# A first hand-synchronised Bass kernel for the three-layer compressed interaction network: layer products on VectorE, contractions on TensorE, evacuation on ScalarE, chunk loops with running semaphore counts

A Trainium2 kernel in raw Bass, reviewed for correctness before it was run.

## The reference

~~~python
import numpy as np
import jax
import jax.numpy as jnp
def _softmax(x, axis=-1):
    return jax.nn.softmax(x, axis=axis)
def _gelu(x):
    return jax.nn.gelu(x, approximate=True)
def _silu(x):
    return jax.nn.silu(x)
def _sigmoid(x):
    return jax.nn.sigmoid(x)
def _layernorm(x, axis=-1, eps=1e-05):
    m = jnp.mean(x, axis=axis, keepdims=True)
    v = jnp.var(x, axis=axis, keepdims=True)
    return (x - m) / jnp.sqrt(v + eps)
def _scatter_add(tgt, idx, src, axis=0):
    return tgt.at[idx].add(src)
def _segment_sum(src, seg, n):
    return jax.ops.segment_sum(src, seg, n)
kernel_name = 'mk_rec_standalone_d1_rec_r8_cb001e'
def setup_inputs(seed: int=0):
    np.random.seed(seed)
    _w = jnp.asarray
    def _rec_inputs():
        import jax
        import jax.numpy as jnp
        _rk = jax.random.key(seed)
        r_inputs = -0.000849101 + 1.0004 * jax.random.normal(jax.random.fold_in(_rk, 1), (512, 39, 16), jnp.float32)
        return r_inputs
    r_inputs = _rec_inputs()
    def _L0_rec_setup():
        import jax, jax.numpy as jnp
        import numpy as np
        B, F0, D = (256, 39, 16)
        LAYER_SIZES = [128, 128, 128]
        key = jax.random.key(seed)
        ks = jax.random.split(key, 1 + 2 * len(LAYER_SIZES))
        inputs = jax.random.normal(ks[0], (B, F0, D), dtype=jnp.float32)
        out = {'inputs': inputs}
        field_nums = [F0]
        for i, size in enumerate(LAYER_SIZES):
            fk = field_nums[-1]
            fan_in = F0 * fk
            scale = np.sqrt(2.0 / (fan_in + size)).astype(np.float32)
            out[f'w{i}'] = jax.random.normal(ks[1 + 2 * i], (F0, fk, size), dtype=jnp.float32) * scale
            out[f'b{i}'] = jnp.zeros((size,), dtype=jnp.float32)
            field_nums.append(size // 2)
        return out
    _L0_rec_all = _L0_rec_setup()
    _L0_rec_in = {k: v for k, v in _L0_rec_all.items() if k in ('w0', 'w1', 'w2', 'b0', 'b1', 'b2')}
    del _L0_rec_all
    return {'r_inputs': r_inputs, 'L0_rec_w0': _L0_rec_in['w0'], 'L0_rec_w1': _L0_rec_in['w1'], 'L0_rec_w2': _L0_rec_in['w2'], 'L0_rec_b0': _L0_rec_in['b0'], 'L0_rec_b1': _L0_rec_in['b1'], 'L0_rec_b2': _L0_rec_in['b2']}
def reference(r_inputs, L0_rec_w0, L0_rec_w1, L0_rec_w2, L0_rec_b0, L0_rec_b1, L0_rec_b2):
    import jax
    import jax.numpy as jnp
    def _L0_rec_ref(inputs, w0, w1, w2, b0, b1, b2):
        import jax, jax.numpy as jnp
        import numpy as np
        B, F0, D = (256, 39, 16)
        LAYER_SIZES = [128, 128, 128]
        x0 = inputs
        xk = inputs
        params = [(w0, b0), (w1, b1), (w2, b2)]
        n_layers = len(params)
        direct = []
        for idx, (W, b) in enumerate(params):
            z = jnp.einsum('bhd,bkd,hks->bsd', x0, xk, W) + b[None, :, None]
            z = jax.nn.relu(z)
            if idx != n_layers - 1:
                half = z.shape[1] // 2
                xk = z[:, :half, :]
                direct.append(z[:, half:, :])
            else:
                direct.append(z)
        logit = jnp.sum(jnp.concatenate(direct, axis=1), axis=-1)
        return logit
    y = _L0_rec_ref(r_inputs, L0_rec_w0, L0_rec_w1, L0_rec_w2, L0_rec_b0, L0_rec_b1, L0_rec_b2)
    return y
_drawn_inputs = setup_inputs
def setup_inputs(seed=0):
    import zlib
    import numpy as np
    out = dict(_drawn_inputs(seed))
    spreads = {'L0_rec_b0': (0.0, 0.1), 'L0_rec_b1': (0.0, 0.1), 'L0_rec_b2': (0.0, 0.1)}
    factors = {}
    for name, (base, spread) in spreads.items():
        noise = np.random.default_rng([zlib.crc32(name.encode()), seed]).standard_normal(out[name].shape)
        drawn = base * np.exp(spread * noise) if base else spread * noise
        out[name] = jnp.asarray(drawn.astype(out[name].dtype))
    for name, factor in factors.items():
        out[name] = (out[name] * factor).astype(out[name].dtype)
    return out
~~~

## The kernel

A first version; none has passed the check yet.

The kernel computes the three interaction layers for 16 chunks of 32 examples, with 512 columns per chunk. VectorE forms field products into a four-slot ring, TensorE contracts them with the weights into one PSUM bank per layer, and ScalarE applies bias and ReLU and copies the hidden maps to both partition halves. Layer 0 uses symmetry: 20 cyclic shifts of the 39 fields, with `w0[i,j] + w0[j,i]` summed on chip, replace all 1521 pairs. Layer 0 of the next chunk runs between layers 1 and 2 of the current one, so that the engines stay busy while maps are evacuated.

~~~python
import concourse.bass as bass
from concourse import mybir
from contextlib import ExitStack
FIELDS = 39
DIM = 16
BATCH = 512
OUT = 128
HALF = OUT // 2
COLS = 512
EXAMPLES = COLS // DIM
CHUNKS = BATCH * DIM // COLS
SHIFTS = FIELDS // 2 + 1
GROUP = 3
ROWS0 = GROUP * FIELDS
TILES0 = -(-SHIFTS // GROUP)
LAST0 = (SHIFTS - GROUP * (TILES0 - 1)) * FIELDS
TILES = (FIELDS + 1) // 2
RING = 4
def cin_kernel(nc, x0, w0a, w0b, w1, w2, b0, b1, b2, out):
    fp32 = mybir.dt.float32
    ALU = mybir.AluOpType
    ACT = mybir.ActivationFunctionType
    AX = mybir.AxisListType
    ctx = ExitStack()
    with ctx:
        def sb(name, shape):
            return ctx.enter_context(nc.sbuf_tensor(name, shape, fp32))
        def pb(name, shape):
            return ctx.enter_context(nc.psum_tensor(name, shape, fp32))
        def sem(name):
            return ctx.enter_context(nc.semaphore(name))
        w0_sb = sb("w0_sb", [128, TILES0, OUT])
        w0t_sb = sb("w0t_sb", [128, TILES0, OUT])
        w1_sb = sb("w1_sb", [128, TILES, OUT])
        w2_sb = sb("w2_sb", [128, TILES, OUT])
        bias = sb("bias", [128, 3])
        field_copies = sb("field_copies", [128, 2, COLS])
        field_shifts = sb("field_shifts", [128, 2, TILES0, COLS])
        field_spread = sb("field_spread", [128, 2, TILES, COLS])
        products = sb("products", [128, RING, 2, COLS])
        maps1 = sb("maps1", [128, COLS])
        maps2 = sb("maps2", [128, COLS])
        direct = sb("direct", [128, 2, COLS])
        last = sb("last", [128, COLS])
        sums = sb("sums", [128, 2, BATCH])
        z0 = pb("z0", [128, COLS])
        z1 = pb("z1", [128, COLS])
        z2 = pb("z2", [128, COLS])
        w0_loaded = sem("w0_loaded")
        w1_loaded = sem("w1_loaded")
        w2_loaded = sem("w2_loaded")
        bias_loaded = sem("bias_loaded")
        fields_loaded = [sem("fields_loaded0"), sem("fields_loaded1")]
        spread_loaded = [[sem(f"spread_loaded{p}{q}") for q in range(2)] for p in range(2)]
        w0_summed = sem("w0_summed")
        products_ready = sem("products_ready")
        products_used = sem("products_used")
        z0_evacuated = sem("z0_evacuated")
        z1_evacuated = sem("z1_evacuated")
        z2_evacuated = sem("z2_evacuated")
        direct_summed = sem("direct_summed")
        last_summed = sem("last_summed")
        stored = sem("stored")
        PAIRS0 = (TILES0 + 1) // 2
        PAIRS = TILES // 2
        PER_ROUND = PAIRS0 + 2 * PAIRS
        assert PAIRS0 % RING == 0 and PER_ROUND % RING == 0
        def at_layer1(c):
            return PAIRS0 + PER_ROUND * c
        def at_layer0(c):
            return at_layer1(c - 1) + PAIRS
        def at_layer2(c):
            return at_layer1(c) + PAIRS + PAIRS0
        SLOT1, SLOT0, SLOT2 = 0, PAIRS % RING, (PAIRS + PAIRS0) % RING
        def chunk(i, d):
            return 2 * i + d, d % 2, i + d // 2 + 1
        block = ctx.enter_context(nc.Block())
        @block.sync
        def _(sp):
            def load_fields(c, par):
                for g in range(GROUP):
                    sp.dma_start(field_copies[g * FIELDS:(g + 1) * FIELDS, par, :],
                                 x0[c, 0:FIELDS, :]).then_inc(fields_loaded[par], 16)
                for g in range(GROUP):
                    n = TILES0 if g < SHIFTS - GROUP * (TILES0 - 1) else TILES0 - 1
                    base = x0[c, g:g + FIELDS, :]
                    src = bass.AP(tensor=base.tensor, offset=base.offset,
                                  ap=[[COLS, FIELDS], [GROUP * COLS, n], [1, COLS]])
                    sp.dma_start(field_shifts[g * FIELDS:(g + 1) * FIELDS, par, 0:n, :],
                                 src).then_inc(fields_loaded[par], 16)
            def load_spread(c, par, q):
                lo, hi = ((0, TILES // 2), (TILES // 2, TILES))[q]
                for half in range(2):
                    n = hi - lo
                    base = x0[c, 2 * lo + half:2 * lo + half + 1, :]
                    src = bass.AP(tensor=base.tensor, offset=base.offset,
                                  ap=[[0, HALF], [2 * COLS, n], [1, COLS]])
                    sp.dma_start(field_spread[half * HALF:(half + 1) * HALF, par, lo:lo + n, :],
                                 src).then_inc(spread_loaded[par][q], 16)
            load_fields(0, 0)
            load_spread(0, 0, 0)
            load_spread(0, 0, 1)
            load_fields(1, 1)
            load_spread(1, 1, 0)
            load_spread(1, 1, 1)
            sp.wait_ge(products_ready, PAIRS0)
            load_fields(2, 0)
            def refill(c, par, more_fields=True):
                if more_fields:
                    sp.wait_ge(products_ready, at_layer0(c + 1) + PAIRS0)
                    load_fields(c + 3, 1 - par)
                sp.wait_ge(products_ready, at_layer2(c) + PAIRS // 2)
                load_spread(c + 2, par, 0)
                sp.wait_ge(products_ready, at_layer2(c) + PAIRS)
                load_spread(c + 2, par, 1)
            with sp.Fori(0, CHUNKS // 2 - 2) as i:
                refill(2 * i, 0)
                refill(2 * i + 1, 1)
            refill(CHUNKS - 4, 0)
            refill(CHUNKS - 3, 1, more_fields=False)
            sp.wait_ge(direct_summed, CHUNKS)
            sp.dma_start(out[0:OUT, :], sums[:, 0, :]).then_inc(stored, 16)
            sp.wait_ge(last_summed, CHUNKS)
            sp.dma_start(out[OUT:2 * OUT, :], sums[:, 1, :]).then_inc(stored, 16)
            sp.wait_ge(stored, 32)
        @block.vector
        def _(dve):
            def multiply0(c, par, use, base, slot, first=False):
                dve.wait_ge(fields_loaded[par], use * 2 * GROUP * 16)
                for k in range(PAIRS0):
                    if not first:
                        dve.wait_ge(products_used, base + k - RING + 1)
                    t, n = 2 * k, min(2, TILES0 - 2 * k)
                    rows = ROWS0 if t + n < TILES0 else LAST0
                    copies = field_copies[0:rows, par, :].unsqueeze(1).to_broadcast([rows, n, COLS])
                    nc.vector.tensor_tensor(products[0:rows, (slot + k) % RING, 0:n, :],
                                            field_shifts[0:rows, par, t:t + n, :], copies,
                                            ALU.mult).then_inc(products_ready, 1)
            def multiply(par, use, maps, base, slot, ks, wait_spread):
                for k in ks:
                    if wait_spread and k in (0, PAIRS // 2):
                        dve.wait_ge(spread_loaded[par][k // (PAIRS // 2)], use * 32)
                    dve.wait_ge(products_used, base + k - RING + 1)
                    s = (slot + k) % RING
                    nc.vector.tensor_tensor(products[:, s, :, :], field_spread[:, par, 2 * k:2 * k + 2, :],
                                            maps[:, :].unsqueeze(1).to_broadcast([128, 2, COLS]),
                                            ALU.mult).then_inc(products_ready, 1)
            def sum_direct(c, par):
                dve.wait_ge(z0_evacuated, 3 * c + 3)
                dve.wait_ge(z1_evacuated, 3 * c + 3)
                nc.vector.tensor_reduce(sums[:, 0, bass.ds(c * EXAMPLES, EXAMPLES)],
                                        direct[:, par, :].rearrange("p (b d) -> p b d", d=DIM),
                                        AX.X, ALU.add).then_inc(direct_summed, 1)
            def sum_last(c):
                dve.wait_ge(z2_evacuated, c + 1)
                nc.vector.tensor_reduce(sums[:, 1, bass.ds(c * EXAMPLES, EXAMPLES)],
                                        last[:, :].rearrange("p (b d) -> p b d", d=DIM),
                                        AX.X, ALU.add).then_inc(last_summed, 1)
            def round(i, d, first=False, more=True):
                c, par, use = chunk(i, d)
                early, late = range(0, PAIRS // 2), range(PAIRS // 2, PAIRS)
                dve.wait_ge(z0_evacuated, 3 * c + 2)
                multiply(par, use, maps1, at_layer1(c), SLOT1, early, True)
                if not first:
                    sum_last(c - 1)
                multiply(par, use, maps1, at_layer1(c), SLOT1, late, True)
                if more:
                    multiply0(*chunk(i, d + 1), at_layer0(c + 1), SLOT0)
                at2 = at_layer2(c) if more else at_layer0(c + 1)
                slot2 = SLOT2 if more else SLOT0
                dve.wait_ge(z1_evacuated, 3 * c + 2)
                multiply(par, use, maps2, at2, slot2, early, False)
                sum_direct(c, par)
                multiply(par, use, maps2, at2, slot2, late, False)
            dve.wait_ge(w0_loaded, 32)
            nc.vector.tensor_tensor(w0_sb[0:ROWS0, :, :], w0_sb[0:ROWS0, :, :], w0t_sb[0:ROWS0, :, :],
                                    ALU.add).then_inc(w0_summed, 1)
            multiply0(0, 0, 1, 0, 0, first=True)
            round(0, 0, first=True)
            with dve.Fori(0, CHUNKS // 2 - 1) as i:
                round(i, 1)
                round(i, 2)
            round(CHUNKS // 2 - 1, 1, more=False)
            sum_last(CHUNKS - 1)
        @block.tensor
        def _(pe):
            def contract(z, weights, tiles, short, base, slot):
                for t in range(tiles):
                    k, j = t // 2, t % 2
                    if j == 0:
                        pe.wait_ge(products_ready, base + k + 1)
                    rows = short if t == tiles - 1 else ROWS0 if tiles == TILES0 else 128
                    mm = nc.tensor.matmul(z[:, :], weights[0:rows, t, :], products[0:rows, (slot + k) % RING, j, :],
                                          start=(t == 0), stop=(t == tiles - 1))
                    if j == 1 or t == tiles - 1:
                        mm.then_inc(products_used, 1)
            def round(i, d, first=False, more=True):
                c, _, _ = chunk(i, d)
                if not first:
                    pe.wait_ge(z1_evacuated, 3 * c)
                contract(z1, w1_sb, TILES, HALF, at_layer1(c), SLOT1)
                if more:
                    pe.wait_ge(z0_evacuated, 3 * c + 3)
                    contract(z0, w0_sb, TILES0, LAST0, at_layer0(c + 1), SLOT0)
                if first:
                    pe.wait_ge(w2_loaded, 32)
                else:
                    pe.wait_ge(z2_evacuated, c)
                contract(z2, w2_sb, TILES, HALF, at_layer2(c) if more else at_layer0(c + 1),
                         SLOT2 if more else SLOT0)
            pe.wait_ge(w0_summed, 1)
            contract(z0, w0_sb, TILES0, LAST0, 0, 0)
            pe.wait_ge(w1_loaded, 32)
            round(0, 0, first=True)
            with pe.Fori(0, CHUNKS // 2 - 1) as i:
                round(i, 1)
                round(i, 2)
            round(CHUNKS // 2 - 1, 1, more=False)
        @block.scalar
        def _(act):
            for half_w, w_sb in ((w0a, w0_sb), (w0b, w0t_sb)):
                act.dma_start(w_sb[0:ROWS0, :, :], half_w).then_inc(w0_loaded, 16)
            for n, b in enumerate((b0, b1, b2)):
                act.dma_start(bias[:, n:n + 1], b).then_inc(bias_loaded, 16)
            for w, w_sb, w_loaded in ((w1, w1_sb, w1_loaded), (w2, w2_sb, w2_loaded)):
                whole = (TILES - 1) * 128
                act.dma_start(w_sb[:, 0:TILES - 1, :],
                              w[0:whole, :].rearrange("(t p) s -> p t s", p=128)).then_inc(w_loaded, 16)
                act.dma_start(w_sb[0:HALF, TILES - 1, :], w[whole:whole + HALF, :]).then_inc(w_loaded, 16)
            def spread_maps(z, layer, maps, direct_out, evacuated):
                for half in range(2):
                    nc.scalar.activation(maps[half * HALF:(half + 1) * HALF, :], z[0:HALF, :], ACT.Relu,
                                         bias=bias[0:HALF, layer:layer + 1]).then_inc(evacuated, 1)
                nc.scalar.activation(direct_out, z[HALF:OUT, :], ACT.Relu,
                                     bias=bias[HALF:OUT, layer:layer + 1]).then_inc(evacuated, 1)
            def round(i, d, first=False, more=True):
                c, par, _ = chunk(i, d)
                act.wait_ge(products_used, at_layer1(c) + PAIRS)
                spread_maps(z1, 1, maps2, direct[HALF:OUT, par, :], z1_evacuated)
                if more:
                    act.wait_ge(products_used, at_layer0(c + 1) + PAIRS0)
                    if not first:
                        act.wait_ge(direct_summed, c)
                    spread_maps(z0, 0, maps1, direct[0:HALF, 1 - par, :], z0_evacuated)
                at2 = at_layer2(c) if more else at_layer0(c + 1)
                act.wait_ge(products_used, at2 + PAIRS)
                if not first:
                    act.wait_ge(last_summed, c)
                nc.scalar.activation(last[:, :], z2[:, :], ACT.Relu,
                                     bias=bias[:, 2:3]).then_inc(z2_evacuated, 1)
            act.wait_ge(bias_loaded, 48)
            act.wait_ge(products_used, PAIRS0)
            spread_maps(z0, 0, maps1, direct[0:HALF, 0, :], z0_evacuated)
            round(0, 0, first=True)
            with act.Fori(0, CHUNKS // 2 - 1) as i:
                round(i, 1)
                round(i, 2)
            round(CHUNKS // 2 - 1, 1, more=False)
def kernel(r_inputs, L0_rec_w0, L0_rec_w1, L0_rec_w2, L0_rec_b0, L0_rec_b1, L0_rec_b2):
    import numpy as np
    import concourse.bacc as bacc
    from concourse import mybir as mb
    from concourse.bass_utils import run_bass_kernel_spmd
    x = np.asarray(r_inputs).reshape(CHUNKS, EXAMPLES, FIELDS, DIM).transpose(0, 2, 1, 3)
    x = x.reshape(CHUNKS, FIELDS, COLS)
    w0 = np.asarray(L0_rec_w0)
    w0a = np.zeros((GROUP, FIELDS, TILES0, OUT), w0.dtype)
    w0b = np.zeros((GROUP, FIELDS, TILES0, OUT), w0.dtype)
    i = np.arange(FIELDS)
    for shift in range(SHIFTS):
        t, g = divmod(shift, GROUP)
        j = (i + shift) % FIELDS
        w0a[g, :, t] = w0[i, j]
        if shift:
            w0b[g, :, t] = w0[j, i]
    arrays = {
        "x0": np.concatenate([x, x], axis=1),
        "w0a": w0a.reshape(ROWS0, TILES0, OUT),
        "w0b": w0b.reshape(ROWS0, TILES0, OUT),
        "w1": np.asarray(L0_rec_w1).reshape(FIELDS * HALF, OUT),
        "w2": np.asarray(L0_rec_w2).reshape(FIELDS * HALF, OUT),
        "b0": np.asarray(L0_rec_b0).reshape(OUT, 1),
        "b1": np.asarray(L0_rec_b1).reshape(OUT, 1),
        "b2": np.asarray(L0_rec_b2).reshape(OUT, 1),
    }
    nc = bacc.Bacc("TRN2", target_bir_lowering=False, num_devices=1)
    args = []
    for name, a in arrays.items():
        arrays[name] = np.ascontiguousarray(a)
        args.append(nc.dram_tensor(name, a.shape, mb.dt.from_np(a.dtype), kind="ExternalInput").ap())
    args.append(nc.dram_tensor("out", (2 * OUT, BATCH), mb.dt.float32, kind="ExternalOutput").ap())
    cin_kernel(nc, *args)
    r = run_bass_kernel_spmd(nc, [arrays], core_ids=[0])
    return np.ascontiguousarray(r.results[0]["out"].T)
~~~

## The check

The check is the build for the chip, then a run in the instruction-level simulator with its race detector on. The run must end, and the outputs must be finite and agree with the reference within bounds. The ways it can end:

A. it passes
B. a data race: two accesses to the same memory (SBUF, PSUM or DRAM) that nothing orders, a PSUM bank conflict among them
C. a semaphore race: a wait that different increments can meet, or an increment or clear that is not ordered with a wait and can change what the wait sees
D. deadlock or hang: instructions wait on each other for ever, whether the build finds the cycle, the simulator stops, or the run times out
E. NaN or inf turns up in an output or on the way
F. wrong values: finite, but they differ from the reference by more than the check allows
G. a read of memory that was never written or still holds another tile's data, or an access out of bounds
H. the build refuses the kernel: no space, an operand or instruction that the hardware rules do not allow, or a check of the builder such as low-precision accumulation
I. the chip stops the program with an error

## The review, before the run

**Constants.** `TILES0` = 7, `LAST0` = 78, `TILES` = 20, `PAIRS0` = 4, `PAIRS` = 10, `PER_ROUND` = 24, `CHUNKS` = 16. SBUF comes to about 173,000 bytes per partition, which fits. `z0`, `z1` and `z2` are one 2 KiB bank each.

**Product ring.** `at_layer1(c)` = 24c+4, `at_layer0(c+1)` = 24c+14, `at_layer2(c)` = 24c+18, and the round ends at 24c+28 = `at_layer1(c+1)`. Modulo 4 these give slots 0, 2, 2, matching `SLOT1`, `SLOT0`, `SLOT2`. Product n reuses the slot of n-4 and waits for `products_used` >= n-3 through `base + k - RING + 1`. `contract` increments 4 times for 7 tiles and 10 times for 20. The last round puts layer 2 at `at_layer0(16)` = 374 = `at_layer1(15)` + 10, slot 2. Safe.

**Loop coverage.** Round 0, then `Fori(0, 7)` with d = 1 and 2 for c = 1..14, then c = 15. `chunk` gives `par` = c%2 and `use` = c//2+1 for d = 0..3. Safe.

**Field buffers.** `load_fields(c + 3, 1 - par)` follows `products_ready` >= `at_layer0(c + 1) + PAIRS0`, so VectorE has finished chunk c+1 in that parity. Six DMAs make 96 per use, and VectorE waits for `use * 2 * GROUP * 16`. The next batch cannot start before that wait has passed, so no other increments can meet it. The last load is chunk 15 in `refill(12)`, with use 8 and value 768.

**Spread buffers.** Each half is refilled after the layer 2 products that read it (+5, +10). The wait is `use * 32` on a semaphore per parity and half. As the Trainium skill (DMA: Bandwidth & Descriptors) says, only a full count proves landing, and every DMA wait here is on a full total.

**Maps.** ScalarE rewrites `maps1` for c+1 after `products_used` >= `at_layer0(c + 1) + PAIRS0`. That implies every layer 1 read by VectorE has finished. `maps2` waits for `at_layer1(c) + PAIRS`, past layer 2 of c-1. VectorE reads after 3c+2, when both halves are written.

**PSUM.** PE rewrites `z1` after `z1_evacuated` >= 3c, `z0` after 3c+3 and `z2` after c. ScalarE reads only after the last matmul's increment. No bank has two engines at once, and `start=(t == 0)` opens each group alone in its bank, as the Trainium skill (PSUM — Partial Sum Buffer) requires.

**`direct`, `last`, `sums`.** The lower half of `direct` for c+1 waits `direct_summed` >= c. The upper half for c needs c-1, already awaited one round earlier. `last` waits `last_summed` >= c. Both sums reach 16 before the stores.

**Deadlock.** `sum_last(c - 1)` needs z2 of c-1, whose products VectorE has already issued. `sum_direct(c)` needs z1 of c, likewise. SP loads fields 2 after 4 products, and fields 3 and spread 2 during round 0, ahead of their use. No cycle was found.

**Unwritten memory.** `field_shifts` for g = 2, t = 6 is never loaded, but k = 3 uses 78 rows, and so does the matmul. Tile 19 of `w1_sb` and `w2_sb` is read on 64 rows only. `field_spread` row 39 is the duplicated field 0 and is not contracted.

**Layout and numerics.** The largest shifted row is 57 of 78. Shifts 1..19 of 39 fields cover each unordered pair once. Weight row 64h+k matches the two partition halves. The output order is 64, 64, 128 and everything is fp32. VectorE's paired inputs all start at partition 0. ScalarE moves between partitions 0 and 64 in blocks of 64.

**Least trust.** `bass.AP(tensor=base.tensor, offset=base.offset, ...)` inside SP's `Fori` relies on `offset` carrying the register part of `x0[c, ...]`. If it did not, the wrong chunk would load or the build would refuse. The AP is described as tensor, offset and steps, so the offset should carry it. Next come the many register-valued waits, and the positional `AX.X, ALU.add` in `tensor_reduce`.

A 0.70, B 0.06, C 0.03, D 0.05, E 0.01, F 0.04, G 0.02, H 0.08, I 0.01

Forecast: A

## The result

The version passed the check.

## Why

The pass shows that the run ended, the race detector stayed quiet, and the outputs were finite and within bounds. The reasons below come from the code. No run with a part left out is shown, so every slip named here is not run.

**Product ring.** Product n takes the slot of product n-4. VectorE waits `dve.wait_ge(products_used, base + k - RING + 1)`, which is `products_used` >= n-3, so PE has finished product n-4. Without the `+ 1`, VectorE could overwrite a slot that PE is still reading, which is a race. The slot constants stay valid across trips because `PER_ROUND` is 24, a multiple of 4, and the assert checks this.

**Last round.** Without layer 0, layer 2 of chunk 15 starts at 374, which is 364 + 10, and this equals `at_layer0(16)`. The line `at2 = at_layer2(c) if more else at_layer0(c + 1)` supplies it on VectorE and ScalarE, and PE carries the same choice.

Suppose all three had used `at_layer2(15)` = 378. In VectorE's code, the wait for the first layer 2 product comes before that product is issued, and it would ask for `products_used` >= 375. In PE's code, only 374 products are consumed before layer 2. VectorE would wait for PE, and PE would wait for a product VectorE had not issued.

**Refilled inputs.** Fields of chunk c+3 overwrite those of c+1. SP first waits `products_ready` >= `at_layer0(c + 1) + PAIRS0`, after VectorE's last read of them. Spread halves are read by layers 1 and 2, and their refills wait at `at_layer2(c)` plus 5 and plus 10. A wait at the layer 1 counts would have let the DMA overwrite tiles that layer 2 still needs. Each later load is issued only after VectorE has passed the previous full total, so the counts of two loads cannot mix.

**Maps and PSUM.** ScalarE rewrites `maps1` only after PE has used all of layer 0 of chunk c+1. VectorE issues those products after its layer 1 reads. `maps2` is protected by `at_layer1(c) + PAIRS` in the same way. PE reopens `z0`, `z1` and `z2` only at 3c+3, 3c and c evacuations, and VectorE never touches PSUM.

**Direct outputs.** Chunk c+1 writes the parity of `direct` that chunk c-1 used. `act.wait_ge(direct_summed, c)` orders this for the lower half. The upper half is written one round later and inherits the same wait.

**Partial tiles.** `field_shifts` rows 78 to 116 of tile 6 are never loaded. VectorE uses `rows = ROWS0 if t + n < TILES0 else LAST0`, and `contract` uses `short`, so both stop at 78. Using 117 rows would have read unwritten memory.

**Arithmetic.** Shifts 1 to 19 over 39 fields give 741 ordered starts, one for each unordered pair. Shift 0 has zero in `w0b`, so the diagonal is counted once.

The chunk addresses built from `base.offset` inside `Fori` must have been right, because chunks hold different random data. The result does not show by what means the builder carries the register there. Nor does it show the size of the error or the run time.

## On a chip

The pass leaves open speed, the rounding of fp32 matmuls on silicon, and behaviour under real engine timing; nothing shown covers these. One known hazard is absent by the code: the Trainium skill (VectorE: DVE Perf Modes) warns that a VectorE instruction may read stale data from the one before it. Here no VectorE instruction reads what VectorE wrote, and no ScalarE activation reads what ScalarE's activations wrote.

## The review in hindsight

The forecast was right. The deciding step was turning the offset functions into numbers: 24c+4, 24c+14 and 24c+18, slots 0, 2, 2, and then 374 for the shortened last round. That closed the likeliest sources of a race or a hang.

Two places were closed more quickly than they deserved. The deadlock paragraph says z2 of c-1 needs products "VectorE has already issued", but does not trace the other links. The fifth early product of layer 1 waits until PE has consumed the first one. PE reaches it only after layer 2 of c-1 and after `z1_evacuated` >= 3c, both of which earlier work supplies. ScalarE's evacuation of z2 waits for `last_summed` >= c-1, which VectorE provides one round earlier. The conclusion holds, and these lines support it for this link.

The start-up waits on weights and biases were covered only by the phrase "every DMA wait here is on a full total", and the wait on `w0_summed` was not mentioned. Written out, `w0_loaded` is 2 × 16, `w1_loaded` and `w2_loaded` are 2 × 16 each, `bias_loaded` is 3 × 16, and PE waits for `w0_summed` before its first matmul.

The doubt about `base.offset` was reasonable, since the printed code alone does not settle it.

## What to carry to other kernels

When several engines share a ring and compute its positions from a formula, write that formula out for the first, a middle and the last round, and check that the slots repeat with the loop. A round that leaves out a stage needs its own base for the stages after it, on every engine that counts. For each refilled buffer, find its last reader and check that the wait can pass only once that reader has finished, not merely the first one. Where a tile is only partly loaded, check that every reader uses the same short row count.
